# A change to a kernel

A Trainium2 kernel in Tile. Each change is traced through the code before it is run; then its result is given, and at the end why.

## The inputs

The reference program's inputs, by name, type and shape:

~~~text
x: float32 [6250, 256]
src: int32 [200000]
dst: int32 [200000]
edge_attr_3: float32 [200000, 3]
L0_gnn_W: float32 [256, 256]
L0_gnn_a_src: float32 [8, 32]
L0_gnn_a_dst: float32 [8, 32]
L0_gnn_edge_W: float32 [256, 3]
L0_gnn_edge_b: float32 [256]
L0_gnn_bias: float32 [256]
L0_mix_Wq: float32 [256, 256]
L0_mix_bq: float32 [256]
L0_mix_Wk: float32 [256, 256]
L0_mix_bk: float32 [256]
L0_mix_Wv: float32 [256, 256]
L0_mix_bv: float32 [256]
L0_mix_Wo: float32 [256, 256]
L0_mix_bo: float32 [256]
L0_mix_W1: float32 [256, 1024]
L0_mix_b1: float32 [1024]
L0_mix_W2: float32 [1024, 256]
L0_mix_b2: float32 [256]
L0_mix_ln1_g: float32 [256]
L0_mix_ln1_b: float32 [256]
L0_mix_ln2_g: float32 [256]
L0_mix_ln2_b: float32 [256]
L0_ffn_W1: float32 [256, 1024]
L0_ffn_b1: float32 [1024]
L0_ffn_Wg: float32 [1024, 8]
L0_ffn_bg: float32 [8]
L0_ffn_Wd: float32 [8, 1024, 256]
L0_ffn_bd: float32 [8, 256]
~~~

## The kernel

This version passes the check below. Parts that the changes do not touch are left out, as marked.

~~~python
import numpy as np
import concourse.bass as bass
import concourse.tile as tile
from concourse import mybir
from concourse.bass import ds
F32 = mybir.dt.float32
FR = mybir.dt.float32r
F16 = mybir.dt.float16
BF = mybir.dt.bfloat16
I32 = mybir.dt.int32
AF = mybir.ActivationFunctionType
ALU = mybir.AluOpType
# ... lines 13 to 15 left out
D = 256
# ... lines 17 to 26 left out
SENT = N
BIG = 1.0e30
WG = tuple(int(np.ceil(11.1 * (g + 1) / NG)) + 2 for g in range(NG))
WMAX = max(WG)
WIN = 113
AOFF = WIN - 1
ADUM = 6400
AROWS = ADUM + 256
COMB = ((74, 98), (50, 74), (23, 50), (10, 23), (0, 10))
NB = len(COMB)
PAIRS = tuple(((0,) if p == 24 else (47 - 2 * p, 48 - 2 * p)) for p in range(25))
MB = ((0, 10), (10, 18), (18, 23), (23, 24), (24, 25))
MBG = tuple(g0 for g0, _ in COMB)
MROW = tuple(128 * PAIRS[p1 - 1][0] for _, p1 in MB)
ROUND = ((0, 12), (12, 25))
RT = tuple(sum(len(PAIRS[p]) for p in range(*r)) for r in ROUND)
REG = tuple(128 * (t + 1) for t in RT)
# ... lines 44 to 49 stand in the diff
def host_consts():
    p = np.arange(128)
    c = {}
    c["ident"] = np.eye(128, dtype=np.float32)
    c["hh"] = (p[:, None] % 8 == p[None, :] % 8).astype(np.float32)
    k = rows_of(np.arange(16))[:, None]
    c["blk16"] = (k == np.arange(16)[None, :]).astype(np.float32)
    m = np.arange(32)[None, None, None, :]
    c["sel"] = (m == 8 * np.arange(4)[None, None, :, None] + 4 * np.arange(2)[None, :, None, None] + (p // 32)[:, None, None, None]).astype(np.float32).reshape(128, 256)
    c["iota"] = np.broadcast_to(p.astype(np.float32), (128, 128)).copy()
    c["p64"] = (p % 64).astype(np.float32)[:, None]
    cp = np.arange(16)
    c["side"] = np.concatenate([cp[None, :] < k, cp[None, :] > k], 1).astype(np.float32)
    q = p % 32
    c["mhi"] = (((p < 36) & (p % 9 < 6)) | (p == 36)).astype(np.float32)[:, None]
    c["mlo"] = (((p < 36) & (p % 9 >= 6)) | (p == 37)).astype(np.float32)[:, None]
    c["byq"] = ((np.arange(4)[None, :] == (p // 9)[:, None]) | ((p == 36) | (p == 37))[:, None]).astype(np.float32)
    c["hm"] = (np.arange(8)[None, None, :] == (4 * np.arange(2)[None, :, None] + (p // 32)[:, None, None])).astype(np.float32).reshape(128, 16)
    c["hm4"] = (np.arange(4)[None, :] == (p // 32)[:, None]).astype(np.float32)
    c["tri"] = (p[:, None] < p[None, :]).astype(np.float32)
    c["low"] = (p[None, :] < p[:, None]).astype(np.float32)
# ... lines 71 to 76 stand in the diff
    off, cols = {}, []
    n = 0
    for k, v in c.items():
        off[k] = (n, n + v.shape[1])
        n += v.shape[1]
        cols.append(v)
    return off, np.ascontiguousarray(np.concatenate(cols, 1).astype(np.float32))
COFF, CONSTS = host_consts()
def host_layout(i):
    g = lambda k: np.ascontiguousarray(np.asarray(i[k]))
    a = {}
    x = g("x")
    a["x"] = np.concatenate([x, np.zeros((NP - N, D), x.dtype)], 0)
    src, dst = g("src"), g("dst")
    it = dst.dtype
    srcp = np.concatenate([src, np.zeros(NCP * 128 - E, it)])
    dstp = np.concatenate([dst, np.full(NCP * 128 + 128 - E, SENT, it)])
# ... lines 94 to 116 left out
    pm = np.zeros((128, NSUB), np.float32)
    wl = np.full((NCP,), WMAX - 1, np.float32)
    for j in range(NSUB):
        w = WG[j // 2]
        cf[: 8 * w, j] = np.repeat(first[8 * j:8 * j + 8], w)
        pm[:, j] = np.arange(128) % w + AOFF
# ... lines 123 to 129 left out
    for b, (g0, g1) in enumerate(COMB):
# ... lines 131 to 143 left out
    a["W"] = g("L0_gnn_W")
# ... lines 145 to 167 left out
    a["tokid"] = np.arange(NP, dtype=np.float32).reshape(NT, 128).T.copy()
# ... lines 169 to 172 left out
class Plan:
    LAT = dict(T=200, S=200, V=180, P=180, D=0)
# ... lines 175 to 180 left out
        self.slots = {n: 0 for names in kinds.values() for n in names}
# ... lines 182 to 184 left out
    def spawn(self, job, rank, at=0):
        self.n += 1
        self.jobs.append(dict(job=job, rank=(rank, self.n), base=at, top=at, want=None, dead=False))
    def step(self, j):
        while True:
# ... lines 190 to 212 left out
            elif k == "put":
                i = next(i for i, h in enumerate(j["held"]) if h[0] == r[1])
                self.slots[j["held"].pop(i)[1]] = j["last"]
                self.moved = True
            elif k == "give":
                i = next(i for i, h in enumerate(j["held"]) if h[0] == r[1])
                self.new.append(j["held"].pop(i))
            elif k == "take":
                i = next(i for i, h in enumerate(self.new) if h[0] == r[1])
# ... lines 222 to 233 left out
            elif k == "spawn":
                self.spawn(r[1], r[2], j["top"])
# ... lines 236 to 278 left out
class K:
    def __init__(self, ctx, nc, tc, A, out):
        self.ctx, self.nc, self.tc, self.A, self.out = ctx, nc, tc, A, out
        ec = ctx.enter_context
        self.cst = ec(tc.tile_pool(name="cst", bufs=1))
        self.ps = ec(tc.tile_pool(name="ps", bufs=1, space=bass.MemoryType.PSUM))
        self.dr = ec(tc.tile_pool(name="dr", bufs=1, space=bass.MemoryType.DRAM))
        self.plan = Plan(dict(zh=["zh0", "zh1"], aT=["aT0", "aT1"], nu=["nu"], sm=["s0", "s1", "s2"], d=["s1", "s2"], tl=["tl0", "tl1", "tl2"]))
    def c(self, name):
        lo, hi = COFF[name]
        return self.cs[:, lo:hi]
    def bank(self, name):
        return self.ps.tile([128, 512], F32, name=self.plan.got[name], bufs=1)
    def regs(self, src, engine, most, why):
        return self.nc.values_load_multi_w_load_instructions(src, engines=[engine], min_val=0, max_val=most, skip_runtime_bounds_check_because=why)[1]
    def split(self, src, hi, lo, n):
        yield "S", 50 + 0.84 * n
        self.nc.scalar.activation(hi, src, AF.Copy)
# ... lines 297 to 315 left out
    def first(self, wk):
        nc, A, cst, dr = self.nc, self.A, self.cst, self.dr
        V, S = nc.vector, nc.scalar
# ... lines 319 to 328 left out
        self.at = dr.tile([NGP, 36, 512], F32, name="at")
        self.grec = dr.tile([128, NGP, 56], I32, name="grec")
        self.reld = dr.tile([NCP * 128], F16, name="reld")
# ... lines 332 to 334 left out
        self.iow = cst.tile([128, WMAX, 2], F16, name="iow")
# ... lines 336 to 342 left out
        self.wdd = dr.tile([NEXP, 128, 4096], F16, name="wdd")
        self.reg = [dr.tile([NEXP * REG[r] + 128, XROW], F32, name=f"reg{r}") for r in range(len(ROUND))]
        self.jk = cst.tile([128, 256], F32, name="junk")
        self.sw, self.sh, self.yi = (cst.tile([128, 1], F32, name=k) for k in ("sw", "shd", "yi"))
    def p_weights(self, wk):
        nc, A = self.nc, self.A
        V, S, PE = nc.vector, nc.scalar, nc.tensor
        W = wk.tile([128, 2, D], F32, name="Wn", bufs=1)
# ... lines 351 to 353 left out
        nc.sync.dma_start(W, A["W"].rearrange("(j p) i -> p j i", p=128))
# ... lines 355 to 359 left out
        Wf = W.rearrange("p a b -> p (a b)")
# ... lines 361 to 390 left out
        for m in range(2):
# ... lines 392 to 394 left out
            for j in range(2):
                PE.matmul(pw[:, 0:8], W[:, j, 128 * m:128 * m + 128], ab[:, j], start=(j == 0), stop=(j == 1))
# ... lines 397 to 404 left out
    def p_stats(self, wk):
        nc, V = self.nc, self.nc.vector
        for b in range(7):
# ... lines 408 to 413 left out
            self.plan.spawn(self.p_batch(wk, b, x), b)
    def p_batch(self, wk, b, x):
# ... lines 416 to 425 left out
        sl = slice(7 * b, 7 * b + 7)
        yield from self.rstd(wk, self.rs[:, sl], st[:, :, 1], 7, "pr")
        yield "V", 80
        V.scalar_tensor_tensor(self.nmr[:, sl], st[:, :, 0], -1.0, self.rs[:, sl], op0=ALU.mult, op1=ALU.mult)
        for k in range(7):
            yield ("spawn", self.p_tile(wk, 7 * b + k, x[:, k, :]), 7 * b + k)
    def p_tile(self, wk, t, x):
        nc = self.nc
        V, S, PE = nc.vector, nc.scalar, nc.tensor
# ... lines 435 to 437 left out
        S.activation(xn, x, AF.Identity, bias=self.nmr[:, t:t + 1], scale=self.rs[:, t:t + 1])
# ... lines 439 to 441 left out
        for j in range(2):
            PE.transpose(pt[:, 128 * j:128 * j + 128], xn[:, 128 * j:128 * j + 128], self.c("ident"))
# ... lines 444 to 459 left out
        r16 = row.bitcast(F16)
# ... lines 461 to 466 left out
    def p_encoder(self, wk):
        nc, A = self.nc, self.A
        V, S = nc.vector, nc.scalar
# ... lines 470 to 477 left out
        eh = wk.tile([128, D], FR, name="eh", bufs=1)
        el = wk.tile([128, D], F32, name="el", bufs=1)
        yield "V", 340
        V.tensor_tensor(est, est, esa, op=ALU.add)
        yield from self.split(est, eh, el, 256)
        yield "V", 270
        V.tensor_scalar(el, el, self.c("mlo"), None, op0=ALU.mult)
        yield "V", 340
        V.scalar_tensor_tensor(est, eh.bitcast(F32), self.c("mhi"), el, op0=ALU.mult, op1=ALU.add)
        for q in range(4):
            yield "V", 270, "i"
            V.tensor_scalar(self.est[:, q], est, self.c("byq")[:, q:q + 1], None, op0=ALU.mult)
    def p_index(self, wk):
        nc, A = self.nc, self.A
        V, S, P = nc.vector, nc.scalar, nc.gpsimd
# ... lines 493 to 502 left out
        nc.scalar.dma_start(sbr, A["slS"].to_broadcast([128, NSUB]))
# ... lines 504 to 506 left out
        self.id16 = self.cst.tile([128, 128], F16, name="id16")
        yield "V", 100
        V.tensor_copy(self.id16, self.c("ident"))
# ... lines 510 to 513 left out
        V.tensor_copy(self.iow, self.c("iota")[:, 0:WMAX, None].to_broadcast([128, WMAX, 2]))
        V.tensor_tensor(self.rel2, sbr, cfs, op=ALU.subtract)
        V.tensor_tensor(self.rel2, self.rel2, pms, op=ALU.subtract)
        on2 = self.ones[0:96, 0:1].to_broadcast([96, 256])
# ... lines 518 to 528 left out
        for n, (a, b, lim) in enumerate(tests):
# ... lines 530 to 532 left out
        for n, (a, b, lim) in list(enumerate(tests))[1:]:
# ... lines 534 to 544 left out
    def p_block(self, wk, t):
        nc, A = self.nc, self.A
        V, S, P = nc.vector, nc.scalar, nc.gpsimd
# ... lines 548 to 560 left out
        dc = lambda n: self.dc[:, ROWC * n + t:ROWC * n + t + 1].to_broadcast([128, 128])
        g16 = lambda v: v.rearrange("p (g c) -> p g c", c=16)
        rq = wk.tile([128, 128], F16, name="m_rq", bufs=1)
# ... lines 564 to 566 left out
        rc = gr[:, :, 16:32].bitcast(F16).rearrange("p g (c z) -> p g c z", z=2)
# ... lines 568 to 570 left out
        S.activation(rc[:, :, :, 1], rc[:, :, :, 0], AF.Copy)
        eq = wk.tile([128, 2, 8, 16], F32, name="m_at", bufs=1)
        for n, o in ((0, 384), (1, 256)):
            yield "V", 200, "i"
            V.tensor_tensor(eq[:, n], g16(bk[:, o:o + 128]), bk[:, 512 + 8 * n:520 + 8 * n][:, :, None].to_broadcast([128, 8, 16]), op=ALU.is_equal)
        yield "V", 340
        V.tensor_tensor(eq, eq, self.c("side").rearrange("p (n c) -> p n c", n=2)[:, :, None, :].to_broadcast([128, 2, 8, 16]), op=ALU.mult)
# ... lines 578 to 602 left out
        for k, v in enumerate((ah, al, ah)):
            nc.scalar.dma_start(aq[3 * k:3 * k + 3], v.bitcast(F32))
        yield ("set", ("pb", t), 2500)
    def p_blocks(self, wk, ts):
        for t in ts:
            if t + 2 < ROWC:
                yield ("ev", ("pb", t + 2))
            yield ("spawn", self.p_block(wk, t), 1 + 0.1 * (ROWC - t))
# ... lines 611 to 623 left out
    def prologue(self, mx):
        self.dc = mx.tile([128, 6 * ROWC], I32, name="dc", bufs=1)
        self.bad = self.cst.tile([128, 20], F32, name="bad")
        with self.tc.tile_pool(name="su", bufs=2, side="right") as wk:
            self.first(wk)
            self.nc.scalar.dma_start(self.dc, self.A["dcols"])
            pl = self.plan
            pl.spawn(self.p_weights(wk), -1)
            pl.spawn(self.p_stats(wk), -2)
            pl.spawn(self.p_encoder(wk), 101)
            pl.spawn(self.p_index(wk), 102)
            pl.spawn(self.p_blocks(mx, (12, 11)), 100)
            pl.run()
    def edge_pools(self, wk, mx):
        self.wk = wk
# ... lines 639 to 641 left out
        z = mx.tile([128, 264], F32, name="m_x1", bufs=1)
        self.nc.vector.memset(z, 0.0)
        self.nc.scalar.dma_start(self.acc.rearrange("(p a) f -> p a f", p=128), z[:, None, :].to_broadcast([128, AROWS // 128, 264]))
        for t in self.at4:
            self.nc.vector.tensor_scalar(t, self.ones[:, 0:1].to_broadcast([128, 512]), self.c("one2"), None, op0=ALU.mult)
    def e_loads(self):
        nc, wk = self.nc, self.wk
        t3 = self.tab.bitcast(F16).rearrange("n (s f) -> s n f", s=2)[:, :, 0:256]
        for i in range(NG):
# ... lines 651 to 657 left out
            rb = wk.tile([128, 2048], F16, name="rb", bufs=2)
            mk = wk.tile([128, 386], BF, name="mk", bufs=3)
            hw = wk.tile([128, 4, 256], F16, name="hw", bufs=2)
            gi = self.gi[i]
            yield "D", 1800
            nc.sync.dma_start(rb, self.reld[g * 2048:g * 2048 + 2048][None, :].to_broadcast([128, 2048]))
            nc.sync.dma_start(at4[0:36].bitcast(F32), self.at[g])
            nc.sync.dma_start(mk, self.mrow[16 * g:16 * g + 16][:, None, :].to_broadcast([16, 8, 386]))
# ... lines 666 to 684 left out
        nc, wk = self.nc, self.wk
# ... lines 686 to 691 left out
                G = wk.tile([128, 8, TROW], F32, name="G", bufs=6)
# ... lines 693 to 698 left out
    def e_scores(self):
        for i in range(NG):
# ... lines 701 to 706 left out
            for q in range(4):
                for j in range(2):
# ... lines 709 to 712 left out
                    yield ("spawn", self.e_pair(i, q, j, n), i)
            yield ("spawn", self.e_softmax(i, list(range(n - 7, n + 1))), i + 0.9)
            self.plan.spawn(self.e_done(i, n), 0)
# ... lines 716 to 718 left out
    def e_pair(self, i, q, j, n):
        nc, wk = self.nc, self.wk
        V, S, PE = nc.vector, nc.scalar, nc.tensor
        at4, rb, mk, hw, _, _ = self.ld[i]
        if j == 0:
            oht = wk.tile([128, 512], F16, name="oht", bufs=2)
# ... lines 725 to 731 left out
        at = self.st[i]
# ... lines 733 to 738 left out
        S.activation(hs, hd, AF.Copy)
# ... lines 740 to 753 left out
    def e_softmax(self, i, prs):
        nc, wk = self.nc, self.wk
        g = NG - 1 - i
        V, S, PE = nc.vector, nc.scalar, nc.tensor
        mk, gi = self.ld[i][2], self.ld[i][4]
        rc = gi[:, 16:32].bitcast(F16).rearrange("p (c z) -> p c z", z=2)
        vm = gi[:, 32:48].bitcast(BF)
        W = WG[g]
        if i >= 2:
            yield ("ev", [("ag", i - 2, 0), ("ag", i - 2, 1)])
        msk = wk.tile([128, 16, W, 2], F16, name="msk", bufs=2)
        yield "V", 60 + 17.5 * W
        V.tensor_tensor(msk, self.iow[:, None, 0:W].to_broadcast([128, 16, W, 2]), rc[:, :, None, :].to_broadcast([128, 16, W, 2]), op=ALU.is_equal)
        yield ("ev", [("g", i, 0), ("g", i, 1)])
        sp = wk.tile([128, 2, 4, 4, 8], F16, name="sp", bufs=1)
        for s in range(2):
            gv = self.gt[i, s].bitcast(F16).rearrange("p (q c) (z f) -> p z q c f", c=4, z=2)[:, :, :, :, 256:264]
# ... lines 771 to 775 left out
        at = self.st.pop(i)
# ... lines 777 to 781 left out
        S.activation(a1, at[:, 0:128], AF.Copy)
# ... lines 783 to 793 left out
        V.tensor_tensor(tm, th[:, :, None].to_broadcast([128, 2, 16]), self.c("blk16")[:, None, :].to_broadcast([128, 2, 16]), op=ALU.mult)
# ... lines 795 to 802 left out
        yield ("put", "sm")
        f = wk.tile([128, 128], F32, name="f")
        yield "V", 263
        V.tensor_tensor_scan(f, mk[:, 0:128], aT, cc[:, 0:1], op0=ALU.add, op1=ALU.max)
        m = wk.tile([128, 128], F32, name="m")
        yield "V", 263
        V.tensor_tensor_scan(m[:, 127::-1], mk[:, 128:0:-1], f[:, 127::-1], cc[:, 1:2], op0=ALU.add, op1=ALU.max)
        d = wk.tile([128, 128], F32, name="f")
        yield "V", 202
        V.tensor_tensor(d, aT, m, op=ALU.subtract)
        yield "S", 100, "i"
        S.activation(self.mref[:, g, :], m[:, 0:128:127], AF.Copy)
        ex = wk.tile([128, 128], F32, name="ex")
        yield "S", 293, "", "e"
        S.activation(ex, d, AF.Exp, scale=self.invs)
        yield ("get", "sm")
# ... lines 819 to 827 stand in the diff
        if i >= 1:
            yield ("ev", [("ag", i - 1, 0), ("ag", i - 1, 1)])
        sh = wk.tile([128, 16, W, 8], F16, name="sh", bufs=1)
        sl = wk.tile([128, 16, W, 8], F16, name="sl", bufs=1)
        w5 = [128, 8, W, 4, 2]
        for s in (1, 0):
# ... lines 834 to 843 stand in the diff
        n = 8
        j = 2 * g + s
# ... lines 846 to 867 stand in the diff
            nu = self.ps.tile([128, 8, W, 4], F32, name="nu", bufs=1)
            yield "T", 605 + 25 * (W > 12), "i"
            for c in range(n):
                k = 8 * s + c
                for z, (o, w) in enumerate(((0, sh), (0, sl), (264, sh))):
                    PE.matmul(nu[:, c], G[:, c, o + 128 * h:o + 128 * h + 128], w[:, k, :, 4 * h:4 * h + 4], start=(z == 0), stop=(z == 2))
            yield "S", 200 + 26.8 * W
            for q in range(4):
                S.activation(ext[32 * q:32 * q + 32, h, :KW], nu[32 * q:32 * q + 32, :n, :, q].rearrange("p c w -> p (c w)"), AF.Copy)
            yield ("put", "nu")
        yield ("set", ("ag", i, s))
        yield ("get", "sm")
        pT = self.bank("sm")
# ... lines 881 to 887 stand in the diff
        yield ("put", "sm")
        yield ("get", "sm")
        pw = self.bank("sm")
        yield "T", 443
        PE.matmul(pw[0:WIN, 0:264], oh[:KW, 0:WIN], rw[:KW], start=True, stop=True)
        ws = wk.tile([128, 264], F32, name="ws")
        yield "S", 275
        S.activation(ws[0:WIN], pw[0:WIN, 0:264], AF.Copy)
        yield ("put", "sm")
        if s == 0 or i > 0:
            yield ("ev", ("st", i - 1 + (s == 0), 1 - s))
# ... lines 899 to 904 stand in the diff
        pl.spawn(self.e_index(), 0)
        pl.spawn(self.e_loads(), 0)
        pl.spawn(self.e_gather(), 0)
        pl.spawn(self.e_scores(), 0)
    def c_batch(self, wk, b):
        nc, A = self.nc, self.A
        V, S, PE, P = nc.vector, nc.scalar, nc.tensor, nc.gpsimd
        g0, g1 = COMB[b]
        ng = g1 - g0
        nb = 2 * ng
        yield ("ev", [("st", NG - 1 - g, s) for g in range(g0, g1) for s in range(2)])
        if b > 0:
            yield ("ev", ("cb", b - 1))
        ei = wk.tile([64, 4], I32, name="c_ei", bufs=1)
        er = wk.tile([64, 64], I32, name="c_er", bufs=1)
        TR = wk.tile([64, 264], F32, name="c_T", bufs=1)
# ... lines 921 to 924 left out
        nc.sync.dma_start(er[:nb], A["entR"][:, 64 * b:64 * b + 64].to_broadcast([nb, 64]))
# ... lines 926 to 944 left out
        for k, (col, dum) in enumerate(((1, float(ADUM + 255)), (0, float(ADUM)))):
# ... lines 946 to 964 left out
        V.tensor_tensor(dg[:nb, :, :nb], self.c("ident")[:nb, None, 0:nb].to_broadcast([nb, 8, nb]), c8[:nb, :, None].to_broadcast([nb, 8, nb]), op=ALU.mult)
# ... lines 966 to 972 left out
        V.tensor_tensor(dg[:nb, :, :nb], bcv, ea[:nb, None, :nb].to_broadcast([nb, 8, nb]), op=ALU.add)
# ... lines 974 to 977 left out
        V.tensor_tensor(rt[:nb], rt[:nb], M[:nb, None, :].to_broadcast([nb, 2, 8]), op=ALU.subtract)
# ... lines 979 to 984 left out
        for k, R in enumerate((TR, FR_)):
            yield "V", 450
            V.tensor_tensor(R[:nb, 0:256].rearrange("p (h e) -> p h e", h=8), R[:nb, 0:256].rearrange("p (h e) -> p h e", h=8), rt[:nb, k, :, None].to_broadcast([nb, 8, 32]), op=ALU.mult)
# ... lines 988 to 996 left out
        S.activation(ro[:nb], po[:nb, 0:264], AF.Copy)
# ... lines 998 to 1001 left out
    def m_weight(self, wk, src, hi, lo, n):
# ... lines 1003 to 1009 left out
        self.nc.scalar.activation(hi, st, AF.Copy)
        yield "V", 70 + 1.05 * n
        self.nc.vector.tensor_tensor(lo, st, hi.bitcast(F32), op=ALU.subtract)
    def m_prep(self, wk):
        nc, A, V, S, PE, P = self.nc, self.A, self.nc.vector, self.nc.scalar, self.nc.tensor, self.nc.gpsimd
# ... lines 1015 to 1017 left out
        for k, n in enumerate(("Wk", "Wv")):
# ... lines 1019 to 1021 left out
        self.brow = wk.tile([96, 512], FR, name="m_brow", bufs=1)
        yield "D", 600
        nc.sync.dma_start(br, A["brow"])
        yield ("set", "br", 2500)
        yield ("ev", "br")
        yield "V", 300
        V.tensor_tensor(br[64:96, 0:256], br[64:96, 0:256], br[64:96, 256:512], op=ALU.add)
        yield "S", 500
        S.activation(self.brow, br, AF.Copy)
        yield "V", 1700
        V.tensor_tensor(br, br, self.brow.bitcast(F32), op=ALU.subtract)
        V.tensor_scalar(br, br, self.c("r1")[0:96], None, op0=ALU.mult)
        V.scalar_tensor_tensor(self.brow, self.brow.bitcast(F32), self.c("r0")[0:96], br, op0=ALU.mult, op1=ALU.add)
        self.kvacc = wk.tile([128, 2, 129], F32, name="m_x1", bufs=1)
        vt = wk.tile([128, 2, 2, 129], F32, name="m_y2", bufs=1)
        self.vt = [vt[:, k] for k in range(2)]
        yield "V", 300
# ... lines 1039 to 1049 stand in the diff
        for m in range(2):
            yield "V", 300
            V.tensor_tensor(self.kvm[:, m, 0:128].rearrange("p (h e) -> p h e", h=4), self.kvacc[:, m, 0:128].rearrange("p (h e) -> p h e", h=4), h4[:, :, None].to_broadcast([128, 4, 32]), op=ALU.mult)
            V.tensor_scalar(self.kvm[:, m, 128:132], h4, self.kvacc[:, m, 128:129], None, op0=ALU.mult)
        wqo = wk.tile([128, 2, 2, 2, 256], FR, name="m_wqo", bufs=1)
        wq, wo = wqo[:, 0], wqo[:, 1]
        self.wq = [wq[:, s] for s in range(2)]
        self.wo = [wo[:, s] for s in range(2)]
        f = lambda w: w.rearrange("p a b -> p (a b)")
        yield from self.m_weight(wk, A["Wq"], f(wq[:, 0]), f(wq[:, 1]), 512)
        yield from self.m_weight(wk, A["Wo"], f(wo[:, 0]), f(wo[:, 1]), 512)
        self.w2 = wk.tile([128, 8, 256], F32, name="m_w2", bufs=1)
        self.b1 = wk.tile([128, 8], F32, name="m_b1", bufs=1)
        self.lnr = wk.tile([128, 4, 256], F32, name="m_lnr", bufs=1)
        lnc = wk.tile([128, 4], F32, name="m_lnc", bufs=1)
        stg = wk.tile([128, 2048], F32, name="big", bufs=1)
        yield "D", 3000
# ... lines 1067 to 1070 left out
        nc.sync.dma_start(self.lnr.rearrange("p a b -> p (a b)"), A["lnrow"].to_broadcast([128, 1024]))
        yield ("set", "ml", 4000)
        yield ("ev", "ml")
        yield "V", 340
        V.tensor_tensor(self.lnr[:, 2, :], self.lnr[:, 2, :], self.lnr[:, 3, :], op=ALU.add)
        self.w1 = [self.wb[:, s].rearrange("p (j f) -> p j f", j=2) for s in range(2)]
        for j in range(2):
            sj = stg[:, 1024 * j:1024 * j + 1024]
            yield "S", 1100
            S.activation(self.w1[0][:, j], sj, AF.Copy, scale=lnc[:, j:j + 1])
            yield "V", 1200
            V.scalar_tensor_tensor(self.w1[1][:, j], sj, lnc[:, j:j + 1], self.w1[0][:, j].bitcast(F32), op0=ALU.mult, op1=ALU.subtract)
        yield ("get", "d")
        d = self.bank("d")
        yield "T", 3500
        for m in range(8):
            for j in range(2):
                PE.matmul(d[:, m:m + 1], stg[:, 1024 * j + 128 * m:1024 * j + 128 * m + 128], lnc[:, 2 + j:3 + j], start=(j == 0), stop=(j == 1))
        yield "V", 80
# ... lines 1090 to 1100 stand in the diff
        nc = self.nc
        V, S, PE = nc.vector, nc.scalar, nc.tensor
        xa = wk.tile([128, 2, 2, 128], FR, name="m_xb", bufs=2)
        yield "D", 600
        nc.sync.dma_start(xa.rearrange("p a b c -> p (a b c)").bitcast(F32), self.xt[t])
        yield ("set", ("ax", t), 2500)
        yield ("ev", ("ax", t))
        yield ("get", "d")
        d = self.bank("d")
        yield "T", 1510
        PE.matmul(d, self.on2[0:2, 0:128], self.brow[0:2, :], start=True, stop=False)
        n = 0
        for j in range(2):
            for s, w in ((0, 0), (0, 1), (1, 0)):
                PE.matmul(d, xa[:, j, s, :], self.wkv[w][:, j, :], start=False, stop=(n == 5))
                n += 1
        r = wk.tile([128, 256], F32, name="m_r", bufs=2)
        yield "S", 275
        S.activation(r, d[:, 0:256], AF.Relu, scale=-1.0)
        yield "S", 310, "", "e"
        S.activation(r, r, AF.Exp, scale=-1.0)
        kp = wk.tile([128, 256], F32, name="m_qp", bufs=2)
        yield "V", 335
        V.scalar_tensor_tensor(kp, d[:, 0:256], 0.0, r, op0=ALU.max, op1=ALU.add)
        vt = self.vt[t % 2]
        yield "S", 275, "i"
        S.activation(vt[:, :, 0:128], d[:, 256:512].rearrange("p (m f) -> p m f", m=2), AF.Copy)
        yield ("put", "d")
        yield ("get", "d")
        d = self.bank("d")
        K = min(128, N - 128 * t)
        yield "T", 460
        for m in range(2):
            PE.matmul(d[:, 129 * m:129 * m + 129], kp[:K, 128 * m:128 * m + 128], vt[:K, m, :], start=True, stop=True)
        ka = self.kvacc.rearrange("p a b -> p (a b)")
        yield "V", 340
        V.tensor_tensor(ka, ka, d[:, 0:258], op=ALU.add)
        yield ("put", "d")
        yield ("set", ("a", t))
    def norm(self, wk, y, sm, nt, bits=False):
        V, S = self.nc.vector, self.nc.scalar
        jk = self.jk
        q = wk.tile([128, 6, 2], F32, name="n_q", bufs=4)
        a = lambda k: q[:, k, 0:nt]
        yield "V", 80
        V.tensor_scalar(a(0), sm[:, 0:nt], -1.0 / D, None, op0=ALU.mult)
        for t in range(nt):
            yield "S", 493
            S.activation(jk, y[:, t], AF.Square, bias=q[:, 0, t:t + 1], accum_out=q[:, 1, t:t + 1])
        yield "V", 80
        V.tensor_scalar(a(1), a(1), 1.0 / D, 1e-5, op0=ALU.mult, op1=ALU.add)
        if bits:
            i = lambda k: a(k).bitcast(I32)
            yield "V", 70
            V.tensor_single_scalar(i(2), i(1), 1, op=ALU.arith_shift_right)
# ... lines 1156 to 1162 stand in the diff
            yield "V", 70
            V.tensor_tensor(a(3), a(2), a(2), op=ALU.mult)
            yield "V", 70
            V.scalar_tensor_tensor(a(3), a(3), -0.5, a(1), op0=ALU.mult, op1=ALU.mult)
            yield "V", 70
            V.scalar_tensor_tensor(a(o), a(3), 1.5, a(2), op0=ALU.add, op1=ALU.mult)
        yield "V", 80
        V.tensor_tensor(a(5), a(4), a(0), op=ALU.mult)
        return q
    def m_loads(self, wk):
        for p in range(25):
            nt, t0 = len(PAIRS[p]), PAIRS[p][0]
            if p >= 2:
                yield ("ev", ("b1", p - 2))
            xb = wk.tile([128, 2, 512], FR, name="m_xb", bufs=2)
            yield "D", 600, "i"
            self.nc.sync.dma_start(xb[:, 0:nt].bitcast(F32), self.xt[t0:t0 + nt].rearrange("t p f -> p t f"))
            if p >= 2:
                yield ("ev", ("b", p - 2))
            x = wk.tile([128, 2, 256], F32, name="m_x", bufs=2)
            yield "D", 600, "i"
            self.nc.sync.dma_start(x[:, 0:nt], self.A["x"][128 * t0:128 * (t0 + nt)].rearrange("(t p) f -> p t f", p=128))
            self.bx[p] = xb, x
            yield ("set", ("bx", p), 2500)
    def m_b(self, wk, p):
        nc = self.nc
        V, S, PE, P = nc.vector, nc.scalar, nc.tensor, nc.gpsimd
# ... lines 1190 to 1216 left out
        for t in range(nt):
# ... lines 1218 to 1230 left out
            V.tensor_tensor(at.rearrange("p (m h e) -> p m h e", m=2, h=4), dv[:, :, 0:128].rearrange("p m (h e) -> p m h e", h=4), z[:, :, :, None].to_broadcast([128, 2, 4, 32]), op=ALU.mult)
# ... lines 1232 to 1235 left out
            for j in range(2):
                PE.transpose(d[:, 128 * j:128 * j + 128], at[:, 128 * j:128 * j + 128], self.c("ident"))
# ... lines 1238 to 1262 left out
        for j in range(2):
            for t in range(nt):
                PE.transpose(d[:, n * j + 128 * t:n * j + 128 * t + 128], y[:, t, 128 * j:128 * j + 128], self.c("ident"))
# ... lines 1266 to 1270 left out
        g2 = lambda k: self.lnr[:, k, None, :].to_broadcast([128, nt, 256])
# ... lines 1272 to 1326 left out
        nc, V, S = self.nc, self.nc.vector, self.nc.scalar
# ... lines 1328 to 1331 left out
        V.tensor_scalar(t, sq, 1e-30, None, op0=ALU.max)
        yield "S", 300, "", "e"
        S.activation(t, t, AF.Ln)
        S.activation(t, t, AF.Exp, scale=0.5)
        yield "V", 300
        V.tensor_single_scalar(b, t.bitcast(I32), 0x7F800000, op=ALU.bitwise_and)
        V.tensor_scalar(inv, b.bitcast(F32), 2.0 ** -13, None, op0=ALU.mult)
        V.reciprocal(s, inv)
        return inv
    def x_weights(self, wk):
        nc, A = self.nc, self.A
        V, S, PE = nc.vector, nc.scalar, nc.tensor
        sq = wk.tile([128, 26], F32, name="x_sq", bufs=1)
        b = wk.tile([128, 16], F32, name="x_b", bufs=1)
        yield "D", 600
        nc.sync.dma_start(b[:, 0:8], A["fb1"])
# ... lines 1348 to 1354 stand in the diff
            for j in range(2):
                yield "S", 1050, "i"
                S.activation(jk[:, 0:1024], stg[:, 1024 * j:1024 * j + 1024], AF.Square, accum_out=sq[:, 2 * e + j:2 * e + j + 1], scale=1.0 if e < 8 else 32.0)
        yield "V", 100
        V.scalar_tensor_tensor(b[:, 8:16], b[:, 0:8], 2.0, b[:, 0:8], op0=ALU.mult, op1=ALU.mult, accum_out=sq[:, 18:19])
        yield ("get", "d")
        d = self.bank("d")
        yield "T", 430
        PE.matmul(d[:, 0:19], self.ones, sq[:, 0:19], start=True, stop=True)
        t = wk.tile([128, 2], F32, name="x_t", bufs=1)
        yield "V", 300
        V.tensor_reduce(t[:, 0:1], d[:, 0:16], axis=AX.X, op=ALU.add)
        V.tensor_reduce(t[:, 1:2], d[:, 16:19], axis=AX.X, op=ALU.add)
        yield ("put", "d")
        wi = yield from self.pow2(wk, self.sw, t[:, 0:1], "x_pw")
        hi = yield from self.pow2(wk, self.sh, t[:, 1:2], "x_ph")
        yield "V", 80
        V.tensor_tensor(self.yi, wi, hi, op=ALU.mult)
# ... lines 1373 to 1379 stand in the diff
            for j in range(2):
                sl = slice(1024 * j, 1024 * j + 1024)
                yield "S", 1050, "i"
# ... lines 1383 to 1389 stand in the diff
        V.memset(zr[:, 0:XROW], 0.0)
        V.memset(zr[:, 1280:1281], 1.0e9)
# ... lines 1392 to 1398 stand in the diff
        nc, A = self.nc, self.A
# ... lines 1400 to 1405 stand in the diff
        fw = wk.tile([128, 2, 2048], FR, name="x_fw")
        stg = wk.tile([128, 2048], F32, name="x_H", bufs=2)
        self.fb1 = wk.tile([128, 8], F32, name="x_b1")
        self.fwg = wk.tile([128, 8, 32], F32, name="x_wg")
        self.fbg = wk.tile([128, 8], F32, name="x_bg")
        self.tok = wk.tile([128, NT], F32, name="x_tok")
        yield "D", 3000
        nc.sync.dma_start(stg, A["fW1"])
        nc.sync.dma_start(self.fb1, A["fb1"])
        nc.sync.dma_start(self.fwg.rearrange("p a b -> p (a b)"), A["fWg"])
        nc.sync.dma_start(self.fbg, A["fbg"].to_broadcast([128, 8]))
        nc.sync.dma_start(self.tok, A["tokid"])
        yield ("set", "xl", 3000)
        yield ("ev", "xl")
        for j in range(2):
            sj = slice(1024 * j, 1024 * j + 1024)
            yield "S", 1050, "i"
            S.activation(fw[:, 0, sj], stg[:, sj], AF.Copy)
# ... lines 1424 to 1426 left out
        self.triB = wk.tile([128, 128], BF, name="x_tri")
        self.onB = wk.tile([128, 128], BF, name="x_on")
        self.run = wk.tile([128, len(ROUND), 8], F32, name="x_run")
        yield "V", 360
        V.tensor_copy(self.triB, self.c("tri"))
        V.tensor_copy(self.onB, self.ones)
        V.memset(self.run, 0.0)
        yield ("set", "xp")
        for b, (p0, p1) in enumerate(MB):
            yield ("ev", ("cb", b))
            for p in range(p0, p1):
                yield ("ev", ("b", p))
                if p >= 3:
                    yield ("ev", ("xh", p - 3))
                yield ("spawn", self.x_first(wk, p), 2000 + p)
        yield ("ev", "xdone")
# ... lines 1443 to 1449 stand in the diff
        self.wd = wk.tile([128, 8, 2, 8, 256], F16, name="s_wd")
        for e in range(8):
            yield "D", 600
            nc.sync.dma_start(self.wd[:, e].rearrange("p s m c -> p (s m c)"), self.wdd[e])
        yield ("set", "xw", 4000)
        yield ("ev", ["xp", "xw"])
        for r in range(len(ROUND)):
            yield from self.x_slots(wk, r)
        yield ("ev", [("xs", n) for n in range(sum(NSLOT))])
        yield ("set", "xdone")
        pool.__exit__(None, None, None)
    def x_first(self, wk, p):
        nc = self.nc
        V, S, PE, P = nc.vector, nc.scalar, nc.tensor, nc.gpsimd
        nt, t0 = len(PAIRS[p]), PAIRS[p][0]
        n = 128 * nt
# ... lines 1466 to 1484 left out
        V.tensor_tensor(x2[:, 0:nt].rearrange("p t (h e) -> p t h e", h=8), x2[:, 0:nt].rearrange("p t (h e) -> p t h e", h=8), r[:, 0:nt, :, None].to_broadcast([128, nt, 8, 32]), op=ALU.mult)
# ... lines 1486 to 1499 left out
        for j in range(2):
            for t in range(nt):
                PE.transpose(d[:, n * j + 128 * t:n * j + 128 * t + 128], xn[:, t, 128 * j:128 * j + 128], self.c("ident"))
# ... lines 1503 to 1507 left out
        Hh = wk.tile([128, 2, 8, 128], F16, name="x_Hh", bufs=2)
        Hl = wk.tile([128, 2, 8, 128], F16, name="x_Hl", bufs=2)
# ... lines 1510 to 1521 left out
        for m in range(8):
# ... lines 1523 to 1531 left out
            if m % 4 == 3:
                u = m // 4
                hv = Hf[:, 4 * u:4 * u + 4, 0:n].rearrange("p m (t c) -> p t m c", t=nt)
                for t in range(nt):
                    yield "S", 613, "i"
                    S.activation(Hh[:, t, 4 * u:4 * u + 4], hv[:, t], AF.Copy, scale=self.sh)
                    yield "V", 663
                    V.scalar_tensor_tensor(Hl[:, t, 4 * u:4 * u + 4], hv[:, t], self.sh, Hh[:, t, 4 * u:4 * u + 4], op0=ALU.mult, op1=ALU.subtract)
# ... lines 1540 to 1549 left out
        for t in range(nt):
            yield "S", 310, "i"
            S.activation(XR[t][:, 1024:1280], x2[:, t], AF.Copy)
            for s, H in ((0, Hh), (1, Hl)):
                yield "D", 600, "i"
                nc.sync.dma_start(XR[t][:, 512 * s:512 * s + 512].bitcast(F16).rearrange("p (m c) -> p m c", m=8), H[:, t].rearrange("p m c -> p (m c)"), transpose=True)
# ... lines 1556 to 1558 left out
        S.activation(ls[:, 0:n], lg[:, 0:n], AF.Copy)
# ... lines 1560 to 1567 left out
        b8 = lambda a: a[:, :, None].to_broadcast([128, nt, 8])
        sl = slice(0, nt)
        yield "V", 90
        V.tensor_tensor(q[:, 0, sl], d[:, 0:8 * nt].rearrange("p (t e) -> p t e", e=8), self.fbg[:, None, :].to_broadcast([128, nt, 8]), op=ALU.add)
        yield ("put", "d")
        yield "V", 90
        V.tensor_reduce(w[:, 0, sl], q[:, 0, sl], axis=AX.X, op=ALU.max)
        yield "V", 90
        V.tensor_tensor(q[:, 1, sl], q[:, 0, sl], b8(w[:, 0, sl]), op=ALU.subtract)
        yield "S", 130, "", "g"
        S.activation(q[:, 2, sl], q[:, 1, sl], AF.Tanh, scale=0.5)
        yield "V", 90
        V.tensor_scalar(q[:, 4, sl], q[:, 2, sl], -1.0, 1.0, op0=ALU.mult, op1=ALU.add)
        yield "V", 90
        V.reciprocal(q[:, 4, sl], q[:, 4, sl])
        yield "V", 90
        V.scalar_tensor_tensor(q[:, 2, sl], q[:, 2, sl], 1.0, q[:, 4, sl], op0=ALU.add, op1=ALU.mult)
        yield "V", 90, "i"
        V.tensor_scalar(q[:, 3, sl], q[:, 1, sl], 0.0, -8.0, op0=ALU.is_equal, op1=ALU.mult)
        yield "V", 90
        V.tensor_tensor(q[:, 3, sl], q[:, 3, sl], self.c("e8")[:, None, :].to_broadcast([128, nt, 8]), op=ALU.add)
        yield "V", 90
        V.tensor_reduce(w[:, 1, sl], q[:, 3, sl], axis=AX.X, op=ALU.min)
        yield "V", 90
        V.tensor_reduce(w[:, 2, sl], q[:, 2, sl], axis=AX.X, op=ALU.add)
        yield "V", 90
        V.tensor_scalar(w[:, 1, sl], w[:, 1, sl], 8.0, None, op0=ALU.add)
        yield "V", 90
        V.reciprocal(w[:, 5, sl], w[:, 2, sl])
        oh = wk.tile([128, 2, 8], BF, name="x_oh", bufs=4)
        yield "V", 90
        V.tensor_tensor(q[:, 4, sl], self.c("e8")[:, None, :].to_broadcast([128, nt, 8]), b8(w[:, 1, sl]), op=ALU.is_equal)
# ... lines 1600 to 1606 left out
        V.tensor_copy(oh[:, sl], q[:, 4, sl])
# ... lines 1608 to 1612 left out
        of = oh[:, sl].rearrange("p t e -> p (t e)")
# ... lines 1614 to 1624 left out
        V.tensor_tensor(q[:, 5, sl], q[:, 5, sl], q[:, 4, sl], op=ALU.mult)
        yield "V", 90
        V.tensor_reduce(w[:, 4, sl], q[:, 5, sl], axis=AX.X, op=ALU.add)
        yield "V", 90
        V.scalar_tensor_tensor(w[:, 4, sl], w[:, 1, sl], float(REG[rd]), w[:, 4, sl], op0=ALU.mult, op1=ALU.add)
# ... lines 1630 to 1636 left out
        V.tensor_copy(ix[:, sl], w[:, 4, sl])
        yield "V", 90
        V.tensor_copy(w[:, 3, sl], self.tok[:, t0:t0 + nt])
# ... lines 1640 to 1649 left out
    def x_slots(self, wk, r):
        nc, A = self.nc, self.A
        V, S, PE = nc.vector, nc.scalar, nc.tensor
# ... lines 1653 to 1684 left out
        PE.transpose(d[0:1, 0:128], h[:, 3:4], self.c("ident"))
        PE.transpose(d[0:1, 128:256], h[:, 0:1], self.c("ident"))
# ... lines 1687 to 1689 left out
        for k in range(NSLOT[r]):
# ... lines 1691 to 1695 left out
            yield ("spawn", self.x_slot(wk, r, k, n, st), 3000 + n)
    def x_slot(self, wk, r, k, n, st):
        nc, A = self.nc, self.A
        V, S, PE, P = nc.vector, nc.scalar, nc.tensor, nc.gpsimd
        reg, R = self.reg[r], REG[r]
        HT = wk.tile([128, 2, 8, 128], F16, name="s_HT", bufs=3)
# ... lines 1702 to 1709 left out
        nc.sync.dma_start(HT.rearrange("p a b c -> p (a b) c"), reg.bitcast(F16)[ds(v, 128)][:, 0:2048], transpose=True)
        nc.sync.dma_start(xr, reg[ds(v, 128)][:, 1024:1282])
        nc.sync.dma_start(bd, A["fbd"][ds(e, 1)].to_broadcast([128, 256]))
        yield ("set", ("sl", n), 4000)
        yield ("ev", ("sl", n))
# ... lines 1715 to 1721 left out
        for m in range(8):
            for s, w in ((0, 0), (0, 1), (1, 0)):
                PE.matmul(d[:, 0:256], HT[:, s, m, :], self.wd[:, ds(e, 1), w, m, :], start=(q == 0), stop=(q == 23))
# ... lines 1725 to 1741 left out
    def general(self, wk):
        nc, A, tc = self.nc, self.A, self.tc
        V, S, PE, P, sy = nc.vector, nc.scalar, nc.tensor, nc.gpsimd, nc.sync
# ... lines 1745 to 1748 left out
        sy.dma_start(st.rearrange("(p a) f -> p a f", p=128), z[:, None, :].to_broadcast([128, AROWS // 128, 272]))
        wB = wk.tile([128, 5, 256], F32, name="g_w", bufs=1)
        sy.dma_start(wB[:, 4, :], A["dstack"][36:37, :].to_broadcast([128, 256]))
        for k, r in enumerate((0, 1, 2, 36)):
            sy.dma_start(wB[:, k, :], A["estack"][r:r + 1, :].to_broadcast([128, 256]))
        tf = self.tab.bitcast(F16)
        with tc.For_i(0, NCP, 1) as i:
# ... lines 1756 to 1761 left out
            sy.dma_start(db, A["dstE"][ds(i, 1), :].to_broadcast([128, 128]))
# ... lines 1763 to 1771 left out
            for o, g in ((hs, gs), (hd, gd)):
                v = g.bitcast(F16)
# ... lines 1774 to 1792 left out
            V.tensor_tensor(dg, self.c("ident")[:, None, :].to_broadcast([128, 8, 128]), al[:, :, None].to_broadcast([128, 8, 128]), op=ALU.mult)
            M = wk.tile([128, 8], F32, name="g_M", bufs=1)
            tm = wk.tile([128, 4, 128], F32, name="g_tm", bufs=1)
            for u in range(2):
# ... lines 1797 to 1799 left out
                V.tensor_tensor(tm, bv, eb[:, None, :].to_broadcast([128, 4, 128]), op=ALU.add)
# ... lines 1801 to 1814 left out
            b = lambda t, k: t[:, k, :, None].to_broadcast([128, 8, 32])
# ... lines 1816 to 1825 left out
    def fallback(self):
        nc, tc = self.nc, self.tc
        rv = nc.values_load(self.flag[0:1, 0:1], min_val=0, max_val=1 << 24, skip_runtime_bounds_check_because="a count of misplaced edges")
        with tc.If(rv > 0):
            with tc.tile_pool(name="gk", bufs=1) as wk:
                self.general(wk)
            self.plan0, pl = self.plan, Plan(self.plan.kinds)
            self.plan = pl
            for k in ["mixed", "wd"] + [("cb", b) for b in range(NB)] + [("b", p) for p in range(25)] + [("st", NG - 1, s) for s in range(2)]:
                pl.events[k] = 0
            pl.spawn(self.x_prep(lambda: None), 2000)
            pl.spawn(self.x_rounds(lambda: None), 2900)
            pl.run()
def body(nc, tc, A, out):
    from contextlib import ExitStack
    with ExitStack() as ctx:
        o = K(ctx, nc, tc, A, out)
        ctx.enter_context(tc.manual_schedule())
        with tc.tile_pool(name="cm", bufs=1) as cm:
            mix = tc.tile_pool(name="mx", bufs=1)
            mx = mix.__enter__()
            o.prologue(mx)
            edge = tc.tile_pool(name="wk", bufs=2, side="right")
            o.edge_pools(edge.__enter__(), mx)
# ... lines 1850 to 1856 stand in the diff
        o.fallback()
        return o
def kernel(**inputs):
    import concourse.bacc as bacc
    from concourse.bass_utils import run_bass_kernel_spmd
    nc = bacc.Bacc("TRN2", target_bir_lowering=False, num_devices=1)
    arrays = {"in_" + k: v for k, v in host_layout(inputs).items()}
    A = {k[3:]: nc.dram_tensor(k, v.shape, mybir.dt.from_np(v.dtype), kind="ExternalInput").ap() for k, v in arrays.items()}
    out = nc.dram_tensor("out", (N, D), F32, kind="ExternalOutput").ap()
    with tile.TileContext(nc) as tc:
        body(nc, tc, A, out)
    r = run_bass_kernel_spmd(nc, [arrays], core_ids=[0])
    return r.results[0]["out"]
~~~

## The check

Each version is built for the chip and then run in the instruction-level simulator with its race detector on. The run must end, and the outputs must be finite and agree with the reference within bounds. A version can fail by a data race, a semaphore race, a deadlock, NaN or inf, wrong values, a read of memory that it has not written, or a refusal by the build. The simulator fills memory that was never written with NaN and refuses most reads of bytes that still belong to an earlier tile. Tile gives a tile its slot at its first write; tiles of one tag take their slots in the order in which the code first writes them, while other ready work may be reordered; a deadlock over slots is found when the kernel is built.

## Change 1, to the kernel above

~~~diff
--- before.py
+++ after.py
@@ -44,6 +44,8 @@
 NSLOT = tuple(t + 7 for t in RT)
 XROW = 1282
 HID = 1024
+ORDER = dict(a=(8, 0.3), b=(24, 2.9), w=(16, 0))
+place = lambda k, n=0: ORDER[k][0] + ORDER[k][1] * n
 NEXP = 8
 def rows_of(v):
     return np.ascontiguousarray(np.repeat(v.reshape((4, 4) + v.shape[1:]).swapaxes(0, 1).reshape(v.shape), 8, axis=0))
@@ -71,6 +73,7 @@
     c["sel8"] = ((p % 32)[:, None] == np.arange(8)[None, :]).astype(np.float32)
     c["e8"] = np.broadcast_to(np.arange(8, dtype=np.float32), (128, 8)).copy()
     c["one2"] = ((p == 36) | (p == 37)).astype(np.float32)[:, None]
+    c["two8"] = (p[:, None] % 8 == np.arange(8)[None, :]).astype(np.float32)
     c["pcol"] = p.astype(np.float32)[:, None]
     c["r0"] = (p % 32 == 0).astype(np.float32)[:, None]
     c["r1"] = (p % 32 == 1).astype(np.float32)[:, None]
@@ -819,9 +822,9 @@
         xp = self.bank("sm")
         yield "T", 110
         PE.transpose(xp[:, 0:128], ex, self.c("ident"))
-        eh = wk.tile([128, 128], F16, name="eh")
-        el = wk.tile([128, 128], F16, name="el")
-        byq = lambda t: t.rearrange("p (q c h) -> p q c h", q=4, c=4)
+        e2 = wk.tile([128, 16, 2, 8], F16, name="eh")
+        eh, el = e2[:, :, 0, :], e2[:, :, 1, :]
+        byq = lambda t: t.rearrange("p (q c) h -> p q c h", q=4)
         xq = xp[:, 0:128].rearrange("p (c q h) -> p q c h", q=4, c=4)
         yield from self.split(xq, byq(eh), byq(el), 128)
         yield ("put", "sm")
@@ -834,10 +837,10 @@
             for o, e in ((sh, eh), (sl, el)):
                 yield "V", 60 + 34.5 * W, "i"
                 V.tensor_tensor(o[:, 8 * s:8 * s + 8].rearrange("p c w (h z) -> p c w h z", z=2), msk[:, 8 * s:8 * s + 8][:, :, :, None, :].to_broadcast(w5),
-                                e[:, 64 * s:64 * s + 64].rearrange("p (c h z) -> p c h z", c=8, z=2)[:, :, None].to_broadcast(w5), op=ALU.mult)
-            yield ("spawn", self.e_aggregate(i, s, msk, eh, el, sh, sl), i + 1.5)
+                                e[:, 8 * s:8 * s + 8].rearrange("p c (h z) -> p c h z", z=2)[:, :, None].to_broadcast(w5), op=ALU.mult)
+            yield ("spawn", self.e_aggregate(i, s, msk, e2, sh, sl), i + 1.5)
         yield ("set", ("sx", i))
-    def e_aggregate(self, i, s, msk, eh, el, sh, sl):
+    def e_aggregate(self, i, s, msk, e2, sh, sl):
         nc, wk = self.nc, self.wk
         V, S, PE = nc.vector, nc.scalar, nc.tensor
         g = NG - 1 - i
@@ -846,22 +849,23 @@
         G = self.gt[i, s].bitcast(F16)
         W = WG[g]
         KW = W * n
+        if i > 0:
+            yield ("ev", ("sw", i - 1, s))
         ext = wk.tile([128, 2, 128], F32, name="ext")
         oh = wk.tile([128, 128], F32, name="oh")
         sq = wk.tile([128, 128], F32, name="sq", bufs=1)
-        yield "S", 562, "i"
+        yield "S", 705, "i"
         S.activation(sq[:KW, :WIN], self.c("iota")[:KW, :WIN], AF.Square, bias=self.rel2[:KW, j:j + 1])
         S.activation(oh[:KW, :WIN], sq[:KW, :WIN], AF.Relu, bias=self.ones[:KW, 0:1], scale=-1.0)
         yield ("get", "sm")
         dn = self.bank("sm")
-        yield "T", 405, "i"
+        yield "T", 205, "i"
         for c in range(n):
             k = 8 * s + c
-            for z, e in enumerate((eh, el)):
-                PE.matmul(dn[0:8, W * c:W * c + W], e[:, 8 * k:8 * k + 8], msk[:, k, :, 0], start=(z == 0), stop=(z == 1))
-        dS = wk.tile([8, 128], F32, name="dS")
+            PE.matmul(dn[0:16, W * c:W * c + W], e2[:, k].rearrange("p z h -> p (z h)"), msk[:, k, :, 0], start=True, stop=True)
+        dS = wk.tile([16, 128], F32, name="dS")
         yield "S", 50 + 6.7 * W
-        S.activation(dS[:, :KW], dn[0:8, :KW], AF.Copy)
+        S.activation(dS[:, :KW], dn[0:16, :KW], AF.Copy)
         yield ("put", "sm")
         for h in range(2):
             yield ("get", "nu")
@@ -881,7 +885,7 @@
         yield "T", 225
         for h in range(2):
             PE.transpose(pT[:KW, 128 * h:128 * h + 128], ext[:, h, :KW], self.c("ident"))
-        PE.transpose(pT[:KW, 256:264], dS[:, :KW], self.c("ident")[0:8, 0:8])
+        PE.matmul(pT[:KW, 256:264], dS[:, :KW], self.c("two8")[0:16], start=True, stop=True)
         rw = wk.tile([128, 264], F32, name="rw")
         yield "S", 275
         S.activation(rw[:KW], pT[:KW, 0:264], AF.Copy)
@@ -899,6 +903,7 @@
         yield "D", 1000
         nc.sync.dma_start(self.acc[ds(self.ld[i][5][s], WIN - 1), :], ws[0:WIN - 1])
         nc.sync.dma_start(self.fp[j:j + 1, :], ws[WIN - 1:WIN])
+        yield ("set", ("sw", i, s))
         yield ("set", ("st", i, s), 1500)
     def edges(self):
         pl = self.plan
@@ -1039,11 +1044,11 @@
         V.memset(self.kvacc, 0.0)
         for k in range(2):
             V.memset(self.vt[k], 1.0)
-        yield ("spawn", self.x_weights(wk), 1070)
+        yield ("spawn", self.x_weights(wk), place("w"))
         for t in range(NT):
             if t >= 2:
                 yield ("ev", ("a", t - 2))
-            yield ("spawn", self.m_a(wk, t), 1000 + t)
+            yield ("spawn", self.m_a(wk, t), place("a", t))
         yield ("ev", [("a", NT - 1), ("a", NT - 2), "wd"])
         self.kvm = wk.tile([128, 2, 132], F32, name="m_kvm", bufs=1)
         h4 = self.c("hm4")
@@ -1090,11 +1095,11 @@
         V.tensor_tensor(self.b1, self.b1, d[:, 0:8], op=ALU.add)
         yield ("put", "d")
         self.bx = {}
-        yield ("spawn", self.m_loads(wk), 1099)
+        yield ("spawn", self.m_loads(wk), place("b"))
         for p in range(25):
             if p >= 1:
                 yield ("ev", ("b1", p - 1))
-            yield ("spawn", self.m_b(wk, p), 1100 + p)
+            yield ("spawn", self.m_b(wk, p), place("b", p))
         yield ("ev", [("b", p) for p in range(25)])
         yield ("set", "mixed")
     def m_a(self, wk, t):
@@ -1156,7 +1161,7 @@
             yield "V", 70
             V.tensor_scalar(i(2), i(2), -1.0, float(0x5F3759DF), op0=ALU.mult, op1=ALU.add)
         else:
-            yield "S", 190, "", "e"
+            yield "S", 333, "", "e"
             S.activation(a(2), a(1), AF.Ln)
             S.activation(a(2), a(2), AF.Exp, scale=-0.5)
         for o in (2, 2, 4) if bits else (4,):
@@ -1348,7 +1353,7 @@
         for e in range(9):
             stg = wk.tile([128, 2048], F32, name="m_w2", bufs=1)
             jk = wk.tile([128, 2048], F32, name="m_wqo", bufs=1)
-            yield "D", 600, "i"
+            yield "D", 3500, "i"
             nc.sync.dma_start(stg, A["fWd"][128 * e:128 * e + 128] if e < 8 else A["fW1"])
             yield ("set", ("xw", e), 4000)
             yield ("ev", ("xw", e))
@@ -1373,7 +1378,7 @@
         for e in range(8):
             stg = wk.tile([128, 2048], F32, name="m_w2", bufs=1)
             h = wk.tile([128, 2, 2048], F16, name="m_wqo", bufs=1)
-            yield "D", 600, "i"
+            yield "D", 3500, "i"
             nc.sync.dma_start(stg, A["fWd"][128 * e:128 * e + 128])
             yield ("set", ("xv", e), 4000)
             yield ("ev", ("xv", e))
@@ -1383,7 +1388,7 @@
                 S.activation(h[:, 0, sl], stg[:, sl], AF.Copy, scale=self.sw)
                 yield "V", 1200
                 V.scalar_tensor_tensor(h[:, 1, sl], stg[:, sl], self.sw, h[:, 0, sl], op0=ALU.mult, op1=ALU.subtract)
-            yield "D", 600
+            yield "D", 3500
             nc.sync.dma_start(self.wdd[e], h.rearrange("p s f -> p (s f)"))
         zr = wk.tile([128, 2048], F32, name="m_w2", bufs=1)
         yield "V", 1400
@@ -1392,7 +1397,7 @@
         yield "D", 600
         for r in range(len(ROUND)):
             for e in range(NEXP + 1):
-                yield "D", 2500, "i"
+                yield "D", 3000, "i"
                 nc.sync.dma_start(self.reg[r][e * REG[r]:e * REG[r] + 128], zr[:, 0:XROW])
         yield ("set", "wd", 3000)
     def x_prep(self, close):
@@ -1400,6 +1405,7 @@
         V, S, PE = nc.vector, nc.scalar, nc.tensor
         yield ("ev", [("st", NG - 1, 0), ("st", NG - 1, 1)])
         close()
+        yield ("set", "xo")
         self.plan.kinds["d"] = ["s1", "s2", "s0", "zh0", "zh1", "aT0", "aT1", "nu"]
         pool = self.tc.tile_pool(name="xm", bufs=1, side="right")
         wk = pool.__enter__()
@@ -1443,7 +1449,7 @@
         pool.__exit__(None, None, None)
     def x_rounds(self, close):
         nc = self.nc
-        yield ("ev", ["mixed", "wd"])
+        yield ("ev", ["mixed", "wd", "xo"])
         close()
         pool = self.tc.tile_pool(name="xs", bufs=1)
         wk = pool.__enter__()
@@ -1850,7 +1856,7 @@
             o.edges()
             o.plan.spawn(o.p_blocks(mx, tuple(range(10, -1, -1))), 0)
             o.plan.spawn(o.comb_chain(cm), 500)
-            o.plan.spawn(o.m_prep(mx), 1000)
+            o.plan.spawn(o.m_prep(mx), place("a"))
             o.plan.spawn(o.x_prep(lambda: edge.__exit__(None, None, None)), 2000)
             o.plan.spawn(o.x_rounds(lambda: mix.__exit__(None, None, None)), 2900)
             o.plan.run()
~~~

### Trace

1. Hunks in diff order.
- `ORDER`, `place`: rank formulas for plan jobs.
- `c["two8"]`: 8 new constant columns; later `COFF` offsets shift by 8.
- `e_softmax`: `eh`, `el` become views of one tile `e2` [128,16,2,8] F16, tag "eh"; tag "el" in `wk` goes; `byq` rewritten.
- `sh`/`sl` product reads `e[:, 8*s:8*s+8]`; the spawn passes `e2`.
- `e_aggregate`: new wait ("sw", i-1, s); `dn` gets one matmul per chunk into 16 partitions; `dS` becomes [16,128]; cost numbers.
- `pT[:KW,256:264]`: transpose replaced by a matmul with `two8`.
- New set ("sw", i, s).
- `m_prep`: ranks of `x_weights`, `m_a`, `m_loads`, `m_b`.
- `norm`, `x_weights`: cost numbers only.
- `x_prep` sets "xo"; `x_rounds` waits on it.
- `body`: rank of `m_prep` goes from 1000 to 8.

2. Constants. Offsets are recomputed by the loop over `c`, and `self.c` reads `COFF`, so names follow the shift. The allocation of `self.cs` is in left-out lines. Growth is 32 bytes per partition.

3. Layout of `e2`. Old: `eh` column (q*4+c)*8+h, that is chunk k=4q+c, head h. New: `eh` is [128,16,8] with chunk step 16 elements, `el` at offset 8; `"p (q c) h -> p q c h", q=4` gives k=4q+c again. Shape [128,4,4,8] matches `xq`; both had three free dims before and still do. `split` writes `hi` on ScalarE; the `lo` line is left out. Starts are at byte 0 and 16, element aligned. Old slice `64*s:64*s+64` covered chunks 8s..8s+7; the new `8*s:8*s+8` covers the same chunks: s=1 gives 8..15, s=0 gives 0..7. Do more dims arise? The view is (c, W broadcast, h, z), four free dims as `w5` had before, with only the c step going from 8 to 16. The values are unchanged.

4. Slots of tag "eh" in `wk` (bufs=2). Softmax i writes `e2` into the slot of softmax i-2; its last readers are the `dn` matmuls of aggregates (i-2, s), emitted before `("set", ("ag", i, s))`. Softmax waits `("ev", [("ag", i - 2, 0), ("ag", i - 2, 1)])` before the write. For i=2 it needs aggregates (0,0), (0,1); i=0,1 use fresh slots. Size is 512 bytes against two tags of 256: equal. The "eh" of `p_encoder` lives in pool "su".

5. `dn` matmul. Stationary `e2[:, k]` merged "(z h)": z step 8, h count 8, contiguous 16 columns, F16. Moving `msk[:, k, :, 0]` F16, W columns. Output 16 partitions from 0. WG is at most ceil(11.1)+2=14, so KW is at most 112; c=7 writes columns 98..111, inside one bank. Does `start=True` per chunk damage earlier chunks? The Trainium skill, "PSUM — Partial Sum Buffer", states that a first matmul clears written-bits over the bank and quadrant, not data. Nothing accumulates here, so c=0..7 all survive. The copy reads `dn[0:16, :KW]`, all written: rows 0..7 hi sums, rows 8..15 lo sums.

6. `two8` matmul. lhsT `dS[:, :KW]` is [16,KW] F32, rhs `two8[0:16]` is [16,8] F32, both starting at partition 0; output [KW,8]. out[w,h] = dS[h,w] + dS[8+h,w], since p%8==h holds for p=h and p=h+8. That is the hi+lo sum formerly accumulated in PSUM, then transposed. An F32 by F32 matmul into PSUM is what the tensor engine supports; `oh`·`rw` is the same operand class. Its neighbours are two fp32 transposes into columns 0..255 of the same bank; the start flag clears their bits only, and `rw` copies data. All three use row tile position 0, so no different row tiles share the bank. Multiplying by 1 and 0 on finite sums adds no NaN: `dS[:, :KW]` is fully written.

7. Event "sw". Aggregate (i,s), i>0, waits for the stores of (i-1,s). Store chain: s=0 waits ("st", i, 1); s=1 waits ("st", i-1, 0). Order: (0,1),(0,0),(1,1),(1,0). Is there a cycle? (1,1) start needs sw(0,1), set after its store without other waits. (1,0) needs sw(0,0), which needs st(0,1). Softmax i+1 needs ag(i,·), set by aggregates depending only on i-1. The wait stands before any `get`, so no bank is held. At most aggregates (i,1),(i,0) are live together, fitting bufs=2 of `ext`, `oh`, `dS`, `rw`, `ws`. The wait only tightens slot reuse.

8. Ranks. `m_prep` 8; `m_a` 8+0.3t up to 22.4 (t=48, from PAIRS); `x_weights` 16; `m_loads` 24; `m_b` 24+2.9p up to 93.6. Edge ranks run i..i+1.5 with NG near 98 (COMB ends at 98), so mixer work now interleaves earlier. Under `manual_schedule` emission order matters. Shared bufs=1 tags in `mx` include "m_x1" (`z`, `kvacc`, `p_block` likely), "m_at", "m_w2", "m_wqo". `x_weights` uses "m_w2"/"m_wqo" before `wqo` and `w2`, separated by the wait on "wd", which remains. `z` is written and read in `edge_pools` before the plan runs. Do `p_blocks` (t=10..0, ranks 1+0.1*(ROWC-t), below 8) overlap with `kvacc`? They still outrank `m_prep` as before; the opening of `m_prep` and most of `p_block` are left out. `m_a` and `m_loads` share "m_xb" bufs=2: `m_a` is throttled by ("a", t-2), and `m_loads` spawns only after a(47), a(48). PSUM names s1, s2 are shared through `get`/`put`; `m_a` holds one bank at a time and puts it before the next get. The scheduler body is left out.

9. "xo". With earlier mixer ranks, "mixed" and "wd" could come before the edges end; `x_rounds` would then close `mx` and open "xs" while the edge pool is open. `["mixed", "wd", "xo"]` orders it after the edge `close()`. In `fallback`, "xo" is not preset, but `x_prep` is spawned there, its "st" events are preset, and it sets "xo" itself. A remaining question: does `x_rounds` open "xs" before `x_prep` opens "xm"? The pools are on different sides, and exit order is unchanged: "xs" closes after "xdone" is set within the same step, "xm" after waiting. Does closing `mx` free tiles `x_first` reads? The `m_b` outputs and `x_first` inputs are left out; "mixed" requires all ("b", p), as in the old wait.

10. Cost numbers alter only the planned order; Tile derives semaphores from tile accesses.

11. Weighing. Layout, PSUM flags and arithmetic close in steps 3, 5, 6; both new events are set on every path. The riskiest new access is the write of `e2` into a reused "eh" slot and the reordered slot use, closed by the ("ag", i-2) wait and `("ev", ("sw", i - 1, s))`. The residual risk is a slot deadlock from the new ranks in unseen lines; no printed line shows one. The forecast is a pass.

Verdict before the run: it passes the check (chance of passing: 72 in 100).

### Result

The version passed the check.

## Why change 1 passed

A near version deadlocked:

~~~text
DeadlockException: Deadlock detected!
Tile ws_12946 (needed by I-12965, InstActivation from kernel.py::897) is waiting for a slot of tag 'ws' (without tag= or offset=, a tile's tag is its name) of pool 'wk' (bufs=2); all of that tag's slots are held by ws_12550, ws_12587.
Tile zh1_13000 (needed by I-13014, InstMatmult from kernel.py::747) is waiting for a slot of tag 'zh1' (without tag= or offset=, a tile's tag is its name) of pool 'ps' (bufs=1); all of that tag's slots are held by zh1_12885.
[cut]
~~~

From that version to this one:

~~~diff
--- before.py
+++ after.py
@@ -850,4 +850,6 @@
         W = WG[g]
         KW = W * n
+        if i > 0:
+            yield ("ev", ("sw", i - 1, s))
         ext = wk.tile([128, 2, 128], F32, name="ext")
         oh = wk.tile([128, 128], F32, name="oh")
@@ -902,4 +904,5 @@
         nc.sync.dma_start(self.acc[ds(self.ld[i][5][s], WIN - 1), :], ws[0:WIN - 1])
         nc.sync.dma_start(self.fp[j:j + 1, :], ws[WIN - 1:WIN])
+        yield ("set", ("sw", i, s))
         yield ("set", ("st", i, s), 1500)
     def edges(self):
~~~

The weak place is `ws` in `e_aggregate`: pool `wk`, bufs=2. `S.activation(ws[0:WIN], ...)` takes the slot, and only the two `nc.sync.dma_start` stores free it. Those stores are emitted after the wait on `("st", i - 1 + (s == 0), 1 - s)`, a serial chain with a 1500 delay per link.

The rule comes from the message: a first write waits for a slot of its tag. In the near version `ws_12946` waits at I-12965 while `ws_12550` and `ws_12587` hold both slots. The message names no trips, so it does not show which aggregates these three tiles belong to. `zh1_13000` likely waits on a ScalarE read queued behind that copy; the rest of the cycle is cut. The build found this deadlock, so no program existed.

`yield ("ev", ("sw", i - 1, s))`, with its set placed after the stores, starts (i,s) only once the stores of (i-1,s) are emitted. That leaves at most one `ws` per s with stores still to emit: two, matching bufs=2.

The original kernel has the same `ws` lines and no such wait. No printed line bounded the count there; the order planned from the old ranks and costs likely kept it within two. The chip: not run.

The trace in hindsight. Step 7 decided it, by counting two live aggregates against bufs=2 of `ws`. One of its statements is false and one understates. "At most aggregates (i,1),(i,0) are live together": (i,1) waits for ("sw", i-1, 1), not ("sw", i-1, 0), so it can also overlap (i-1,0); the bound is one per s, still two. "The wait only tightens slot reuse" is true of what the wait does but does not say that it is needed: the version without it deadlocks on `ws`.

Step 8 guessed ("`p_block` likely", and "below 8" with `ROWC` not printed). Steps 2, 3, 8 and 9 rested on left-out lines. The pass settles, for the build and simulator, the slot-deadlock doubt of step 11, the pool order of step 9 and the `two8` sum.

To carry over. When ranks or costs of a hand-ordered schedule change, look at each tag whose tile is written before a wait and freed after it. Count how many such tiles can be written before their readers are emitted, compare with `bufs`, and find the event that enforces the bound.
